# A change to a kernel

A Trainium2 kernel in raw Bass. Each change is traced through the code before it is run; then its result is given, and at the end why.

## The inputs

From the reference program:

~~~python
kernel_name = 'mk_hybrid_d1_jaxref_r4_a2e620'
~~~

The reference program's inputs, by name, type and shape:

~~~text
L0_attn_a_x: float32 [32, 512, 256]
L0_attn_a_causal_mask: bool [1, 1, 512, 512]
L0_attn_a_W_qkv: float32 [256, 768]
L0_attn_a_W_out: float32 [256, 256]
L0_attn_b_Wq: float32 [256, 256]
L0_attn_b_Wk: float32 [64, 256]
L0_attn_b_Wv: float32 [64, 256]
L0_attn_b_Wo: float32 [256, 256]
L0_attn_b_q_gain: float32 [16]
L0_attn_b_pair_mix: float32 [8, 2, 2]
L0_ffn_W1: float32 [1024, 256]
L0_ffn_b1: float32 [1024]
L0_ffn_W2: float32 [256, 1024]
L0_ffn_b2: float32 [256]
~~~

## The kernel

This version passes the check below. Parts that the changes do not touch are left out, as marked.

~~~python
from contextlib import ExitStack
import numpy as np
import concourse.bass as bass
from concourse import mybir
ALU = mybir.AluOpType
ACT = mybir.ActivationFunctionType
X = mybir.AxisListType.X
F32 = mybir.dt.float32
F32R = mybir.dt.float32r
BF16 = mybir.dt.bfloat16
P = 128
NSEQ, S, D = 32, 512, 256
NT = S // P
KB = D // P
H, HD = 16, 16
HB = H // KB
HV = HD + 1
VW = 2 * HD
FF = 4 * D
FB = FF // P
KVH = 4
REP = H // KVH
W = 64
# ... lines 24 to 30 stand in the diff
ROOT_SCALE = 0.375
# ... lines 32 to 38 stand in the diff
    COL[_name] = (_at, _at + _w)
    _at += _w
NCONST = _at
def constants():
    c = np.zeros((P, NCONST), np.float32)
    def put(name, value):
        c[:, COL[name][0]:COL[name][1]] = np.asarray(value, np.float32).reshape(P, -1)
# ... lines 46 to 48 left out
    head = np.repeat(np.arange(HB), HV)[None, :]
    put("heads", p // HD == head)
    put("parity", (p // HD) % 2 == np.arange(2)[None, :])
# ... lines 52 to 58 stand in the diff
    table = lambda a, b: np.concatenate([a, b], 1).reshape(NT, P, HD).transpose(1, 0, 2)
    put("cos", table(cos, cos))
    put("sin", table(sin, -sin))
    return c
def needed(value):
    return not isinstance(value, int) or value > 0
def build(nc, x, w_qkv, w_out, w_b, wo_b, gain, mix, w1, b1, w2, b2, const, out):
    with ExitStack() as ctx:
        def sb(name, shape, dt=F32):
            return ctx.enter_context(nc.sbuf_tensor(name, shape, dt))
        def sem(name):
            return ctx.enter_context(nc.semaphore(name))
        cst = sb("cst", [P, NCONST])
        C = {n: cst[:, a:b] for n, (a, b) in COL.items()}
        ident, causal = C["ident"], C["causal"]
        ident_b = sb("ident_b", [P, P], BF16)
# ... lines 75 to 81 stand in the diff
        wob_h, wob_l = (sb(f"wob_{n}", [P, 2, D], F32R) for n in "hl")
        w1t = sb("w1t", [P, KB, FF], F32R)
        w2t = sb("w2t", [P, FB, D], F32R)
# ... lines 85 to 113 left out
        at, ff = Norm("at_"), Norm("ff_")
# ... lines 115 to 124 left out
        a_qz = sb("a_qz", [P, KB, 2, S])
# ... lines 126 to 133 left out
        b_step = sb("b_step", [P, NT, H + KVH])
        b_rs = sb("b_rs", [P, NT, H + KVH])
        b_sq = a_eq[:, :, 0:QK]
# ... lines 137 to 146 stand in the diff
        b_nT = a_relu[:, 1].rearrange("p (r n) -> p r n", r=REP)
        b_m = sb("b_m", [P, 2, 2 * 4], F32R)
        b_den = sb("b_den", [P, H])
        b_y, b_yh, b_yl = a_y, a_yh, a_yl
        Q = [ctx.enter_context(nc.psum_tensor(f"Q{n}", [P, S], F32)) for n in range(4)]
        HID = [ctx.enter_context(nc.psum_tensor(f"HID{n}", [P, S], F32)) for n in range(2)]
        Y = [ctx.enter_context(nc.psum_tensor(f"Y{n}", [P, S], F32)) for n in range(2)]
# ... lines 154 to 159 left out
        gain_in, loaded_first, loaded, setup, rounded, abs_sums, setup_pe, thr_set, quantised, prepared, ones_set = (sem(n) for n in (
            "gain_loaded", "qkv_weights_loaded", "weights_loaded", "setup_steps", "weights_rounded", "abs_row_sums", "abs_sum_ready", "thresholds_ready",
            "quantise_steps", "weights_prepared", "constants_set"))
        pool_gate, dve_gate = sem("pool_gate"), sem("dve_gate")
        x_in, stored = sem("x_loaded"), sem("x_stored")
        f_h, f_rr, f_act, f_lo, f_w2, f_out = (sem(n) for n in (
            "f_hidden_ready", "f_relu_ready", "f_hi_ready", "f_lo_ready", "f_down_done", "f_added"))
        (a_vp, a_v_s, a_kn, a_kt_s, a_qk, a_eq_s, a_rq_s, a_ph, a_qz_s, a_sc0, a_sc1, a_sc2, a_sc3, a_sm, a_u, a_st, a_o, a_ne, a_nt, a_dn,
         a_yn, a_t, a_h, a_l, a_p, a_out) = (sem("a_" + n) for n in (
             "v_projected", "v_ready", "k_turned", "k_ready", "qk_projected", "q_exp", "q_relu",
             "phi_ready", "q_split_by_parity", "scores_rows_0", "scores_rows_1", "scores_rows_2", "scores_rows_3", "scores_masked", "state_summed",
             "state_ready", "numerators", "numerators_evacuated", "numerators_turned",
# ... lines 172 to 191 stand in the diff
        block = ctx.enter_context(nc.Block())
        N_LOADS = 10
# ... lines 194 to 269 left out
        def _(pe):
# ... lines 271 to 284 left out
            def norm_half(n, turn, hf, bank):
                pe.wait_ge(n.normed, turn * NT + 2 * hf + 2)
                for k in range(KB):
                    for t in range(2):
                        mm = pe.transpose(bank[:, k * D + t * P:k * D + (t + 1) * P],
                                          n.xn[:, 2 * hf + t, k * P:(k + 1) * P], ident)
                mm.then_inc(n.turned, 1)
# ... lines 292 to 302 stand in the diff
                    pe.wait_ge(f_act, own * FB + 3)
                else:
                    pe.wait_ge(f_act, (carry + 1) * FB)
                norm_half(at, turn, hf, HID[0])
            def f_norm(turn):
# ... lines 308 to 313 stand in the diff
                if fb == 0:
                    pe.wait_ge(ff.lo, turn * 2 + 2)
                if fb == (UPS - 2 if banks is ONE_HID else UPS - 1) and at_turn is not None:
                    pe.wait_ge(at.lo, at_turn * 2 + 2)
# ... lines 318 to 389 left out
            def program(guarded):
                def phase1(s):
# ... lines 392 to 394 left out
                    def up(fb):
                        f_up(own if fb < UPS else carry, fb, turn_b, ONE_HID)
                    def down(fb):
                        f_down(own if fb < DOWNS else carry, fb)
                    def own_norm():
                        if own is not None:
                            f_norm(own)
                    def next_norm(half):
                        at_half(turn_b, half, own, carry)
# ... lines 404 to 481 left out
                    def turn_y(ch):
                        pe.wait_ge(a_yn, a * NT + ch + 1)
                        for k in range(KB):
                            mm = pe.transpose(Q[2][:, k * P:(k + 1) * P], a_y[:, k * P:(k + 1) * P], ident)
                        mm.then_inc(a_t, 1)
                    def project(ch):
                        pe.wait_ge(a_l, a * NT + ch + 1)
                        three(Q[2][:, 0:D], lambda k: (a_yh[:, k, :], a_yl[:, k, :]),
                              lambda k: (wout_h[:, k, :], wout_l[:, k, :]), KB).then_inc(a_p, 1)
# ... lines 491 to 552 left out
                    down(3)
                def phase2(s):
                    b, n, own, carry = s.b, second_turn(s.b), first_turn(s.a), second_turn(s.c)
# ... lines 556 to 671 stand in the diff
                                mm = pe.transpose(Q[2][:, (2 * i + rp) * P:(2 * i + rp + 1) * P],
                                                  b_nT[:, 2 * rp + i], ident)
                        mm.then_inc(b_nt, 1)
                    def turn_y(t):
                        pe.wait_ge(b_yn, b * NT + t + 1)
# ... lines 677 to 679 left out
                    def project(t):
                        pe.wait_ge(b_l2, b * NT + t + 1)
                        three(Q[2][:, 0:D], lambda k: (b_yh[:, k, :], b_yl[:, k, :]),
                              lambda k: (wob_h[:, k, :], wob_l[:, k, :]), 2).then_inc(b_pp, 1)
                    if b is None:
# ... lines 685 to 687 left out
                        qk(s.next_a, 1)
# ... lines 689 to 751 stand in the diff
                qk(0, 0)
# ... lines 753 to 757 left out
        def _(act):
# ... lines 759 to 767 left out
            def norm_hi(n, turn, banks, halves=range(2)):
                for hf in halves:
                    act.wait_ge(n.turned, turn * 2 + hf + 1)
                    act.activation(n.xh[:, :, hf * D:(hf + 1) * D],
                                   banks[hf][:, :].rearrange("p (k n) -> p k n", k=KB), ACT.Copy).then_inc(n.hi, 1)
            def f_norm(turn):
                if needed(turn * FB):
                    act.wait_ge(f_h, turn * FB)
                norm_hi(ff, turn, HID)
# ... lines 777 to 803 left out
            def raw(b, t):
# ... lines 805 to 807 left out
                if needed(b * NT + t - 1):
# ... lines 809 to 816 stand in the diff
                def phase1(s):
                    a, own, carry = s.a, second_turn(s.c), first_turn(s.b)
                    def relu(fb):
                        turn = own if fb < UPS else carry
                        if turn is not None:
                            f_relu(turn, fb, ONE_HID)
                    def own_norm():
                        if own is not None:
                            f_norm(own)
                    def next_norm(half):
                        if s.b is not None:
                            norm_for_b(s, AT_HID, (half,))
# ... lines 829 to 895 left out
                def phase2(s):
                    b, own, carry = s.b, first_turn(s.a), second_turn(s.c)
                    def relu(fb):
# ... lines 899 to 938 stand in the diff
                                       Q[3][:, :].rearrange("p (e r q) -> p r e q", e=2, r=REP), ACT.Copy).then_inc(b_ne, 1)
                    def y_hi(t):
                        act.wait_ge(b_t2, b * NT + t + 1)
                        if needed(b * NT + t):
                            act.wait_ge(b_pp, b * NT + t)
                        act.activation(b_yh[:], Q[2][:, 0:D].rearrange("p (k n) -> p k n", k=2), ACT.Copy).then_inc(b_h2, 1)
# ... lines 945 to 950 left out
                    if s.a is not None:
# ... lines 952 to 998 stand in the diff
                steps(act, phase1, phase2)
            both_ways(act, program)
        @block.vector
        def _(dve):
            dve.wait_ge(gain_in, 16)
            dve.tensor_reduce(wide_f[:, 0:1], gains[:, 0:H], X, ALU.max, apply_absolute_value=True).then_inc(setup, 1)
# ... lines 1005 to 1013 left out
            def prepare_rest():
# ... lines 1015 to 1038 left out
                dve.tensor_scalar(thr[:, 0:2], thr[:, 0:2], 0.5, None, ALU.mult).then_inc(thr_set, 1)
                dve.wait_ge(ones_set, 5)
# ... lines 1041 to 1047 stand in the diff
            def norm_stats(n, turn, src, tiles):
                if tiles[0] == 0 and needed(turn * NT):
# ... lines 1050 to 1079 left out
            def f_norm_lo(turn):
                if turn is not None:
                    norm_lo(ff, turn, HID)
# ... lines 1083 to 1093 left out
            def finish_second(s):
                if s.c is not None:
                    f_finish(second_turn(s.c), x3, x3)
# ... lines 1097 to 1121 left out
            def program(guarded):
# ... lines 1123 to 1125 left out
                    def low(fb):
                        f_lo_part(own if fb < UPS else carry, fb)
                    def own_apply():
                        f_apply(own, x3)
                    def own_norm_lo():
                        f_norm_lo(own)
                    def next_stats():
                        if s.b is not None:
                            stats_for_b(s)
                    def next_apply():
                        if s.b is not None:
                            norm_apply(at, turn_b, x2)
                    def next_norm_lo(half):
                        if s.b is not None:
                            norm_lo(at, turn_b, AT_HID, (half,))
# ... lines 1141 to 1150 left out
                            dve.tensor_scalar(a_qz[:, m, e, :], a_qT[:, m, :], C["parity"][:, e:e + 1], None,
                                              ALU.mult).then_inc(a_qz_s, 1)
# ... lines 1153 to 1181 left out
                    def y_lo(ch):
                        dve.wait_ge(a_h, a * NT + ch + 1)
                        dve.tensor_tensor(a_yl[:], Q[2][:, 0:D].rearrange("p (k n) -> p k n", k=KB), a_yh[:],
                                          ALU.subtract).then_inc(a_l, 1)
# ... lines 1186 to 1248 left out
                def phase2(s):
                    b, own, carry = s.b, first_turn(s.a), second_turn(s.c)
                    turn_a = first_turn(s.next_a)
                    def low(fb):
# ... lines 1253 to 1260 stand in the diff
                    def next_apply():
                        if s.next_a is not None:
                            norm_apply(at, turn_a, x0)
                    def next_norm_lo(half):
                        if s.next_a is not None:
                            norm_lo(at, turn_a, AT_HID, (half,))
# ... lines 1267 to 1314 left out
                    def norm_qk(t):
# ... lines 1316 to 1318 left out
                        if needed(j - 1):
                            dve.wait_ge(b_lo, j - 1)
                        dve.tensor_tensor(b_qr[:, t % 2], b_qn[:, t % 2],
# ... lines 1322 to 1341 stand in the diff
                        dve.reciprocal(b_den[:], o[:, :, HD]).then_inc(b_dn, 1)
                        dve.wait_ge(b_dn, b * NT + t + 1)
                        if needed(b * NT + t):
                            dve.wait_ge(b_t2, b * NT + t)
                        dve.tensor_tensor(b_y[:].rearrange("p (h j) -> p h j", j=HD), o[:, :, 0:HD],
                                          b_den[:].unsqueeze(2).broadcast_to([P, H, HD]), ALU.mult).then_inc(b_yn, 1)
                    def y_lo(t):
                        dve.wait_ge(b_h2, b * NT + t + 1)
                        dve.tensor_tensor(b_yl[:], Q[2][:, 0:D].rearrange("p (k n) -> p k n", k=2), b_yh[:],
                                          ALU.subtract).then_inc(b_l2, 1)
# ... lines 1352 to 1371 left out
                    sums(3)
# ... lines 1373 to 1430 stand in the diff
                    residual(3)
# ... lines 1432 to 1441 left out
        def _(pool):
# ... lines 1443 to 1462 left out
            def root(tmp, chain, start, dst, ready):
# ... lines 1464 to 1474 left out
                last = pool.tensor_tensor(dst, y, u, ALU.mult)
# ... lines 1476 to 1483 left out
            def program(guarded):
# ... lines 1485 to 1520 left out
                quantise()
# ... lines 1522 to 1535 stand in the diff
        "w2": W2.T,
# ... lines 1537 to 1553 left out
~~~

## The check

Each version is built for the chip and then run in the instruction-level simulator with its race detector on. The run must end, and the outputs must be finite and agree with the reference within bounds. A version can fail by a data race, a semaphore race, a deadlock, NaN or inf, wrong values, a read of memory that it has not written, or a refusal by the build. The simulator fills memory that was never written with NaN and refuses most reads of bytes that still belong to an earlier tile.

## Change 1, to the kernel above

~~~diff
--- before.py
+++ after.py
@@ -24,7 +24,6 @@
 NBL = S // W
 QK = (H + KVH) * HD
 NB = QK + KVH * HD
-SLOT = 4 * HD
 LN_EPS, A_EPS, RMS_EPS, Q_EPS = 1e-5, 1e-6, 1e-6, 1e-5
 MASKED = -1e30
 BR = 32
@@ -32,7 +31,7 @@
 UPS, DOWNS = 5, 4
 ROOT_GUESS = 0x5F3759DF
 SAFE_SCORE = 40.0
-_WIDTHS = dict(ident=P, causal=P, heads=HB * HV, parity=2, qodd=P, qfirst=P,
+_WIDTHS = dict(ident=P, causal=P, heads=HB * HV, parity=2, qodd=P, qodd_rows=2 * P, qfirst_rows=2 * P, hot=2 * W,
                cos=NT * HD, sin=NT * HD)
 COL, _at = {}, 0
 for _name, _w in _WIDTHS.items():
@@ -52,7 +51,10 @@
     k, qq = np.arange(P)[:, None], np.arange(W)[None, :]
     odd = np.where(k < W, qq < k, k - W <= qq)
     put("qodd", np.where(np.tile(odd.T, (2, 1)), 0.0, MASKED))
-    put("qfirst", np.where(np.tile(((k < W) & (k <= qq)).T, (2, 1)), 0.0, MASKED))
+    row = (np.arange(P) % BR)[:, None] + BR * np.arange(2)[None, :]
+    put("qodd_rows", np.where(odd.T, 0.0, MASKED)[row])
+    put("qfirst_rows", np.where(((k < W) & (k <= qq)).T, 0.0, MASKED)[row])
+    put("hot", row[:, :, None] == np.arange(W))
     inv = (1.0 / np.float32(10000.0) ** (np.arange(0, HD, 2, dtype=np.float32) / HD)).astype(np.float32)
     ang = np.outer(np.arange(S, dtype=np.float32), inv)
     cos, sin = np.cos(ang).astype(np.float32), np.sin(ang).astype(np.float32)
@@ -75,7 +77,9 @@
         neg_ident = sb("neg_ident", [P, P], F32R)
         ident_r = sb("ident_r", [P, P], F32R)
         qmask = sb("qmask", [P, P], BF16)
-        qfirst = sb("qfirst", [P, P], BF16)
+        qodd_rows = sb("qodd_rows", [P, 2, P], BF16)
+        qfirst_rows = sb("qfirst_rows", [P, 2, P], BF16)
+        hot = sb("hot", [P, 2, W], BF16)
         wqkv_h, wqkv_l = (sb(f"wqkv_{n}", [P, KB, 3 * D], F32R) for n in "hl")
         wout_h, wout_l = (sb(f"wout_{n}", [P, KB, D], F32R) for n in "hl")
         wb_h, wb_l = (sb(f"wb_{n}", [P, KB, NB], F32R) for n in "hl")
@@ -137,10 +141,10 @@
         b_qn, b_rsn, b_qr = (a_s[:, 0].rearrange("p a n -> p (a n)")[:, n * 2 * QK:(n + 1) * 2 * QK].rearrange(
             "p (u h d) -> p u h d", u=2, h=H + KVH) for n in range(3))
         b_raw = a_s[:, 1].rearrange("p a n -> p (a n)")[:, 0:NT * QK].rearrange("p (t n) -> p t n", t=NT)
-        b_p = a_qz
-        b_qs = sb("b_qs", [P, 2, H, 4, HD], F32R)
-        b_ks = sb("b_ks", [P, 2, KVH, 4, HD], F32R)
-        b_qT = sb("b_qT", [P, 2, NBL, REP * W], F32R)
+        b_p = a_qz[:].rearrange("p k e n -> p (k e) n")
+        b_qs = sb("b_qs", [P, 2, H, 2, HD], F32R)
+        b_ks = sb("b_ks", [P, 2, 2, KVH, 2, HD], F32R)
+        b_qT = sb("b_qT", [P, NBL, REP * W], F32R)
         b_kT = sb("b_kT", [P, 2, S], F32R)
         b_v = sb("b_v", [P, NT, KVH, VW])
         b_vm = sb("b_vm", [P, NT, KVH, VW])
@@ -172,20 +176,18 @@
              "denominator_steps", "normalised", "y_transposed", "y_hi", "y_lo", "projected", "added"))
         a_sc = (a_sc0, a_sc1, a_sc2, a_sc3)
         (b_qkv, b_raw_s, b_sq_s, b_v_s, b_ss_s, b_ch, b_rs_s, b_vm_s, b_rot, b_ro, b_rc_s, b_qr_s, b_hi, b_lo, b_t, b_te, b_mm,
-         b_mx, b_s0, b_s1, b_ex, b_o, b_ne, b_nt, b_dn, b_yn, b_t2, b_h2, b_l2, b_pp, b_out) = (sem("b_" + n) for n in (
+         b_mx, b_s0, b_s1, b_s2, b_s3, b_ex, b_o, b_ne, b_nt, b_dn, b_yn, b_t2, b_h2, b_l2, b_pp, b_out) = (sem("b_" + n) for n in (
              "projected", "raw_ready", "squares", "v_ready", "sums_of_squares", "rstd_steps", "rstd_ready", "straddling_v_ready",
              "rotated", "sine_products", "cosine_products", "qk_normed", "stack_hi", "stack_lo", "qk_transposed", "qk_evacuated",
-             "scores_for_max", "max_ready", "scores_even_groups", "scores_odd_groups", "exp_ready", "numerators",
+             "scores_for_max", "max_ready", "scores_group_0", "scores_group_1", "scores_group_2", "scores_group_3", "exp_ready", "numerators",
              "numerators_evacuated", "numerators_turned", "denominators", "normalised",
              "y_transposed", "y_hi", "y_lo", "out_projected", "added"))
-        b_s = (b_s0, b_s1)
+        b_s = (b_s0, b_s1, b_s2, b_s3)
         AT_HID = (HID[0], HID[0])
-        A_SCORES = (Q[3], Q[0], Q[1], HID[1])
+        A_SCORES = B_SCORES = (Q[3], Q[0], Q[1], HID[1])
         ONE_HID, TWO_HID = (HID[0], HID[0]), (HID[0], HID[1])
         def turn_bank(t, j):
-            if t < 2:
-                return (Q[2], Q[3], Q[2])[j]
-            return HID[(t, t + 1, t)[j] % 2]
+            return Q[3] if j and t == 0 else Q[2]
         QK_ORDER = (2, 3, 0, 1)
         def table(name, t, lo, hi):
             return C[name].rearrange("p (t d) -> p t d", t=NT)[:, t, lo:hi].unsqueeze(1).broadcast_to([P, H + KVH, hi - lo])
@@ -292,11 +294,9 @@
             def norm_transpose(n, turn, banks):
                 for hf in range(2):
                     norm_half(n, turn, hf, banks[hf])
-            def at_half(turn, hf, own, carry, b=None):
+            def at_half(turn, hf, own, carry):
                 if turn is None:
                     return
-                if hf == 0 and b is not None:
-                    pe.wait_ge(b_te, b * 12 + 11)
                 if hf:
                     pe.wait_ge(at.lo, turn * 2 + 1)
                 elif own is not None:
@@ -308,6 +308,14 @@
                 if needed(turn * FB):
                     pe.wait_ge(f_act, turn * FB)
                 norm_transpose(ff, turn, HID)
+            def f_half(turn, hf):
+                if turn is None:
+                    return
+                if hf:
+                    pe.wait_ge(ff.lo, turn * 2 + 1)
+                elif needed(turn * FB):
+                    pe.wait_ge(f_act, turn * FB)
+                norm_half(ff, turn, hf, HID[0])
             def f_up(turn, fb, at_turn=None, banks=TWO_HID):
                 if turn is None:
                     return
@@ -556,116 +564,113 @@
                     a_done = NSEQ if s.a is None else s.a + 1
                     turn_a = first_turn(s.next_a)
                     def up(fb):
-                        if fb in (2, 3) and own is not None:
-                            pe.wait_ge(b_te, b * 12 + 3 * fb + 3)
-                        if fb == UPS and carry is not None:
-                            pe.wait_ge(a_sm, a_done * 16)
-                        f_up(own if fb < UPS else carry, fb, turn_a)
+                        f_up(own if fb < UPS else carry, fb, turn_a, ONE_HID)
                     def down(fb):
                         f_down(own if fb < DOWNS else carry, fb)
-                    def own_norm():
-                        if own is not None:
-                            f_norm(own)
+                    def own_norm(half):
+                        f_half(own, half)
                     def next_norm(half):
-                        at_half(turn_a, half, own, carry, b)
-                    def turn_qk(t, j):
-                        if j == 0:
-                            pe.wait_ge(b_lo, b * NT + t + 1)
-                        if j == 2:
-                            pe.wait_ge(b_te, b * 12 + 3 * t + 1)
-                        elif t == 0:
-                            if j == 0:
-                                pe.wait_ge(a_out, a_done * NT)
+                        at_half(turn_a, half, own, carry)
+                    def turn_q(t):
+                        pe.wait_ge(b_lo, b * NT + t + 1)
+                        if t == 0:
+                            pe.wait_ge(a_out, a_done * NT)
                         elif t == 1:
-                            pe.wait_ge(b_te, b * 12 + 3 - j)
-                        elif own is not None:
-                            pe.wait_ge(f_act, own * FB + t - 1 + j)
+                            pe.wait_ge(b_te, b * 8 + 1)
                         else:
-                            pe.wait_ge(f_act, (carry + 1) * FB)
-                        if t == 3 and j == 0:
-                            pe.wait_ge(b_te, b * 12 + 9)
-                        src = b_ks[:, t % 2] if j == 2 else b_qs[:, t % 2, 8 * j:8 * j + 8]
-                        src = src.rearrange("p h s d -> p (h s d)")
-                        for r in range(2 if j == 2 else REP):
-                            mm = pe.transpose(turn_bank(t, j)[:, r * P:(r + 1) * P].bitcast(F32R),
-                                              src[:, r * P:(r + 1) * P], ident_r[:])
+                            pe.wait_ge(b_out, b * NT + t - 1)
+                        for r in range(REP):
+                            mm = pe.transpose(turn_bank(t, 0)[:, r * P:(r + 1) * P].bitcast(F32R),
+                                              b_qs[:, t % 2, KVH * r:KVH * (r + 1)].rearrange("p h s d -> p (h s d)"), ident_r[:])
                         mm.then_inc(b_t, 1)
-                    def keys(bl, g2, gp, nk):
+                    def turn_k(t):
+                        if t:
+                            pe.wait_ge(b_te, b * 8 + 2 * t + 1)
+                        for m in range(2):
+                            mm = pe.transpose(turn_bank(t, 1)[:, m * P:(m + 1) * P].bitcast(F32R),
+                                              b_ks[:, t % 2, m].rearrange("p h s d -> p (h s d)"), ident_r[:])
+                        mm.then_inc(b_t, 1)
+                    def rows_of(g):
+                        return slice(BR * g, BR * g + BR)
+                    def keys(bl, g, m, nk):
                         at_key = max(bl - 1, 0) * W
-                        return b_kT[64 * g2:64 * g2 + 64, gp, at_key:at_key + nk]
-                    def for_max(bl, g2, nk):
-                        dst = Q[g2][:, 0:4 * nk].rearrange("p (u k) -> p u k", u=4)
-                        pe.matmul(dst, ident_b[:], qmask[:, P - nk:P].unsqueeze(1).broadcast_to([P, 4, nk]),
+                        return b_kT[rows_of(g), m, at_key:at_key + nk]
+                    def for_max(bl, g, nk):
+                        at_col = bl % 2 * REP * W
+                        dst = B_SCORES[g][:, at_col:at_col + 2 * nk].rearrange("p (u k) -> p u k", u=2)
+                        pe.matmul(dst, ident_b[:], qmask[:, P - nk:P].unsqueeze(1).broadcast_to([P, 2, nk]),
                                   start=True, stop=False, skip_group_check=True)
-                        for gp in range(2):
-                            for rp in range(2):
-                                mm = pe.matmul(dst[:, 2 * gp + rp, :],
-                                               b_qT[64 * g2:64 * g2 + 64, gp, bl, rp * P:(rp + 1) * P],
-                                               keys(bl, g2, gp, nk), start=False, stop=True, skip_group_check=True)
+                        for rp in range(2):
+                            for m in range(2):
+                                mm = pe.matmul(dst[:, rp, :], b_qT[rows_of(g), bl, rp * P:(rp + 1) * P],
+                                               keys(bl, g, m, nk), start=False, stop=True, skip_group_check=True)
                         mm.then_inc(b_mm, 1)
-                    def mask(bl, g2):
-                        rows = slice(W * g2, W * g2 + W)
-                        pe.matmul(Q[g2][:, :].rearrange("p (u q) -> p u q", u=8), (qmask if bl else qfirst)[rows, :],
-                                  ident_b[rows, rows].unsqueeze(1).broadcast_to([W, 8, W]),
-                                  start=True, stop=False, skip_group_check=True)
-                    def score(bl, g2, gp):
-                        return pe.matmul(Q[g2][:, gp * REP * W:(gp + 1) * REP * W], keys(bl, g2, gp, P),
-                                         b_qT[64 * g2:64 * g2 + 64, gp, bl, :],
+                    def mask(bl, g, m, blocks=1):
+                        n, at_col = blocks * REP, bl % 2 * REP * W
+                        table = qodd_rows if bl else qfirst_rows
+                        pe.matmul(B_SCORES[g][:, at_col:at_col + n * W].rearrange("p (u q) -> p u q", u=n),
+                                  table[rows_of(g), m, :], hot[rows_of(g), m, :].unsqueeze(1).broadcast_to([BR, n, W]),
+                                  start=(m == 0 and (guarded or bl % 2 == 0)), stop=False, skip_group_check=True)
+                    def score(bl, g, m):
+                        at_col = bl % 2 * REP * W
+                        return pe.matmul(B_SCORES[g][:, at_col:at_col + REP * W], keys(bl, g, m, P), b_qT[rows_of(g), bl, :],
                                          start=False, stop=not guarded, skip_group_check=True)
-                    def scores(bl):
-                        j = b * NBL + bl
-                        if bl % 2 == 0:
-                            pe.wait_ge(b_te, b * 12 + 3 * (bl // 2) + 3)
-                        if bl == 0:
+                    def scores(t):
+                        pe.wait_ge(b_te, b * 8 + 2 * t + 2)
+                        if t == 0:
                             pe.wait_ge(b_v_s, (b + 1) * NT)
-                        if not guarded:
-                            if bl:
-                                pe.wait_ge(b_ex, j * 2 - 1)
-                            mask(bl, 0)
-                            if bl:
-                                pe.wait_ge(b_ex, j * 2)
-                            mask(bl, 1)
-                            for gp in range(2):
-                                for g2 in range(2):
-                                    mm = score(bl, g2, gp)
-                                    if gp:
-                                        mm.then_inc(b_s[g2], 1)
+                        else:
+                            pe.wait_ge(b_ne, b * NT + t)
+                            pe.wait_ge(b_ex, (b * NT + t) * KVH)
+                        if guarded:
+                            for bl in (2 * t, 2 * t + 1):
+                                for g in range(KVH):
+                                    for_max(bl, g, W if bl == 0 else P)
+                                    pe.wait_ge(b_mx, (b * NBL + bl) * KVH + g + 1)
+                                    for m in range(2):
+                                        mask(bl, g, m)
+                                    for m in range(2):
+                                        score(bl, g, m)
+                                    for rp in range(2):
+                                        mm = pe.matmul(B_SCORES[g][:, bl % 2 * REP * W + rp * P:bl % 2 * REP * W + (rp + 1) * P],
+                                                       b_m[:, bl % 2, 2 * g + rp:2 * g + rp + 1].broadcast_to([P, P]),
+                                                       neg_ident[:], start=False, stop=True, skip_group_check=True)
+                                    if bl % 2:
+                                        mm.then_inc(b_s[g], 1)
                             return
-                        for g2 in range(2):
-                            if bl:
-                                pe.wait_ge(b_ex, j * 2 - 1 + g2)
-                            for_max(bl, g2, W if bl == 0 else P)
-                            pe.wait_ge(b_mx, j * 2 + g2 + 1)
-                            mask(bl, g2)
-                            for gp in range(2):
-                                score(bl, g2, gp)
-                            for u in range(4):
-                                mm = pe.matmul(Q[g2][:, u * P:(u + 1) * P],
-                                               b_m[:, bl % 2, 4 * g2 + u:4 * g2 + u + 1].broadcast_to([P, P]),
-                                               neg_ident[:], start=False, stop=True, skip_group_check=True)
-                            mm.then_inc(b_s[g2], 1)
-                    def numer(bl):
-                        t, e = divmod(bl, 2)
-                        if e == 0:
+                        for m in range(2):
                             if t:
-                                pe.wait_ge(b_ne, b * NT + t)
+                                for g in range(KVH):
+                                    mask(2 * t, g, m, 2)
                             else:
-                                pe.wait_ge(b_v_s, (b + 1) * NT)
-                                pe.wait_ge(b_te, b * 12 + 5)
-                            if t == 1:
-                                pe.wait_ge(b_vm_s, (b + 1) * 32)
-                        pe.wait_ge(b_ex, (b * NBL + bl + 1) * 2)
-                        v = b_v[:, t] if e or t == 0 else b_vm[:, t]
-                        for g in range(KVH):
-                            gp, g2 = divmod(g, 2)
-                            pe.matmul(Q[3][VW * g:VW * (g + 1), e * REP * W:(e + 1) * REP * W], v[:, g, :],
-                                      b_p[:, e, g2, gp * REP * W:(gp + 1) * REP * W],
-                                      start=(e == 0), stop=True, skip_group_check=True).then_inc(b_o, 1)
+                                for bl in range(2):
+                                    for g in range(KVH):
+                                        mask(bl, g, m)
+                        for bl in (2 * t, 2 * t + 1):
+                            for m in range(2):
+                                for g in range(KVH):
+                                    mm = score(bl, g, m)
+                                    if bl % 2 and m:
+                                        mm.then_inc(b_s[g], 1)
+                    def numer(t):
+                        pe.wait_ge(b_ex, (b * NT + t + 1) * KVH)
+                        if t == 0:
+                            pe.wait_ge(b_v_s, (b + 1) * NT)
+                        if t == 1:
+                            pe.wait_ge(b_vm_s, (b + 1) * 32)
+                        for e in range(2):
+                            v = b_v[:, t] if e or t == 0 else b_vm[:, t]
+                            for g in range(KVH):
+                                mm = pe.matmul(Q[3][VW * g:VW * (g + 1), e * REP * W:(e + 1) * REP * W], v[:, g, :],
+                                               b_p[:, g, e * REP * W:(e + 1) * REP * W],
+                                               start=(e == 0), stop=True, skip_group_check=True)
+                                if e:
+                                    mm.then_inc(b_o, 1)
                     def turn_numer(t):
                         pe.wait_ge(b_ne, b * NT + t + 1)
-                        if t == 0:
-                            pe.wait_ge(b_te, b * 12 + 6)
-                        if t:
+                        if t < NT - 1:
+                            pe.wait_ge(b_te, b * 8 + 2 * t + 4)
+                        else:
                             pe.wait_ge(b_out, b * NT + t)
                         for i in range(2):
                             for rp in range(2):
@@ -689,63 +694,52 @@
                         return
                     up(5)
                     down(4)
+                    turn_q(0)
+                    turn_k(0)
+                    down(5)
                     up(6)
+                    scores(0)
+                    turn_q(1)
+                    down(6)
                     up(7)
-                    turn_qk(0, 0)
-                    turn_qk(0, 1)
-                    down(5)
-                    turn_qk(0, 2)
-                    scores(0)
-                    down(6)
+                    turn_k(1)
+                    numer(0)
+                    down(7)
+                    own_norm(0)
                     scores(1)
-                    own_norm()
-                    turn_qk(1, 0)
-                    turn_qk(1, 1)
-                    down(7)
-                    turn_qk(1, 2)
-                    numer(0)
+                    turn_numer(0)
+                    own_norm(1)
+                    turn_y(0)
+                    up(0)
+                    project(0)
                     numer(1)
-                    up(0)
+                    turn_q(2)
+                    down(0)
+                    turn_k(2)
+                    up(1)
                     scores(2)
-                    turn_numer(0)
-                    up(1)
-                    turn_qk(2, 0)
-                    turn_y(0)
-                    scores(3)
-                    down(0)
-                    turn_qk(2, 1)
-                    turn_qk(2, 2)
-                    project(0)
-                    numer(2)
-                    numer(3)
-                    up(2)
-                    turn_qk(3, 0)
-                    scores(4)
                     turn_numer(1)
                     down(1)
-                    turn_qk(3, 1)
                     turn_y(1)
-                    scores(5)
-                    numer(4)
+                    up(2)
                     project(1)
-                    turn_qk(3, 2)
-                    numer(5)
-                    scores(6)
+                    numer(2)
+                    turn_q(3)
                     next_norm(0)
+                    turn_k(3)
+                    down(2)
+                    scores(3)
                     turn_numer(2)
+                    next_norm(1)
+                    turn_y(2)
+                    project(2)
+                    numer(3)
                     up(3)
-                    numer(6)
-                    turn_y(2)
-                    scores(7)
-                    down(2)
-                    project(2)
-                    next_norm(1)
-                    numer(7)
-                    down(3)
                     turn_numer(3)
-                    up(4)
                     qk(s.next_a, 0, b)
                     turn_y(3)
+                    down(3)
+                    up(4)
                     qk(s.next_a, 1, b)
                     project(3)
                 norm_transpose(at, 0, Q)
@@ -809,8 +803,8 @@
                     act.wait_ge(b_ss_s, b * NT + t - 1)
                 act.activation(b_sq[:, t % 2], Q[t % 2][:, 0:QK], ACT.Square).then_inc(b_sq_s, 1)
                 act.activation(b_raw[:, t], Q[t % 2][:, 0:QK], ACT.Copy).then_inc(b_raw_s, 1)
-                if t == 0 and needed(b * NBL):
-                    act.wait_ge(b_o, b * NBL * KVH)
+                if t == 0 and needed(b * NT):
+                    act.wait_ge(b_o, b * NT * KVH)
                 act.activation(b_v[:, t, :, 0:HD], Q[t % 2][:, QK:NB].rearrange("p (h j) -> p h j", h=KVH),
                                ACT.Copy).then_inc(b_v_s, 1)
             def program(guarded):
@@ -899,40 +893,41 @@
                         turn = own if fb < UPS else carry
                         if turn is not None:
                             f_relu(turn, fb)
-                    def own_norm():
+                    def own_norm(half):
                         if own is not None:
-                            f_norm(own)
+                            if half == 0 and needed(own * FB):
+                                act.wait_ge(f_h, own * FB)
+                            norm_hi(ff, own, AT_HID, (half,))
                     def next_norm(half):
                         if s.next_a is not None:
                             norm_for_a(s, AT_HID, (half,))
                     def stack_hi(t):
                         act.wait_ge(b_qr_s, b * NT + t + 1)
-                        if needed(b * 12 + 3 * t - 3):
-                            act.wait_ge(b_t, b * 12 + 3 * t - 3)
-                        act.activation(b_qs[:, t % 2, :, 0:2, :], b_qr[:, t % 2, 0:H, :].unsqueeze(2).broadcast_to([P, H, 2, HD]),
+                        if needed(b * NT + t - 1):
+                            act.wait_ge(b_t, b * 8 + 2 * t - 2)
+                        act.activation(b_qs[:, t % 2, :, 0, :], b_qr[:, t % 2, 0:H, :], ACT.Copy).then_inc(b_hi, 1)
+                        act.activation(b_ks[:, t % 2, 0], b_qr[:, t % 2, H:, :].unsqueeze(2).broadcast_to([P, KVH, 2, HD]),
                                        ACT.Copy).then_inc(b_hi, 1)
-                        act.activation(b_ks[:, t % 2, :, 0::2, :], b_qr[:, t % 2, H:, :].unsqueeze(2).broadcast_to([P, KVH, 2, HD]),
-                                       ACT.Copy).then_inc(b_hi, 1)
-                    def evacuate(t, j):
-                        if t == 0 and j == 0 and needed(b * NBL):
-                            act.wait_ge(b_s0, b * NBL)
-                            act.wait_ge(b_s1, b * NBL)
-                        act.wait_ge(b_t, b * 12 + 3 * t + j + 1)
-                        if j < 2:
-                            act.activation(b_qT[:, j, 2 * t:2 * t + 2, :].rearrange("p e (r q) -> p r e q", r=REP),
-                                           turn_bank(t, j)[:, :].rearrange("p (r e q) -> p r e q", r=REP, e=2), ACT.Copy).then_inc(b_te, 1)
-                        else:
-                            act.activation(b_kT[:, :, t * P:(t + 1) * P],
-                                           turn_bank(t, j)[:, 0:2 * P].rearrange("p (r n) -> p r n", r=2), ACT.Copy).then_inc(b_te, 1)
-                    def exps(bl):
-                        j = b * NBL + bl
-                        if needed(j - 1):
-                            act.wait_ge(b_o, (j - 1) * KVH)
-                        for g2 in range(2):
-                            act.wait_ge(b_s[g2], j + 1)
-                            act.activation(b_p[:, bl % 2, g2, :], Q[g2][:, :], ACT.Exp).then_inc(b_ex, 1)
+                    def evacuate_q(t):
+                        if t == 0 and needed(b * NT):
+                            for group in b_s:
+                                act.wait_ge(group, b * NT)
+                        act.wait_ge(b_t, b * 8 + 2 * t + 1)
+                        act.activation(b_qT[:, 2 * t:2 * t + 2, :].rearrange("p e (r q) -> p r e q", r=REP),
+                                       turn_bank(t, 0)[:, :].rearrange("p (r e q) -> p r e q", r=REP, e=2), ACT.Copy).then_inc(b_te, 1)
+                    def evacuate_k(t):
+                        act.wait_ge(b_t, b * 8 + 2 * t + 2)
+                        act.activation(b_kT[:, :, t * P:(t + 1) * P],
+                                       turn_bank(t, 1)[:, 0:2 * P].rearrange("p (m n) -> p m n", m=2), ACT.Copy).then_inc(b_te, 1)
+                    def exps(t):
+                        j = b * NT + t
+                        if needed(j):
+                            act.wait_ge(b_o, j * KVH)
+                        for g in range(KVH):
+                            act.wait_ge(b_s[g], j + 1)
+                            act.activation(b_p[:, g, :], B_SCORES[g][:, :], ACT.Exp).then_inc(b_ex, 1)
                     def evacuate_numer(t):
-                        act.wait_ge(b_o, (b * NBL + 2 * t + 2) * KVH)
+                        act.wait_ge(b_o, (b * NT + t + 1) * KVH)
                         if needed(b * NT + t):
                             act.wait_ge(b_nt, b * NT + t)
                         act.activation(b_nT.rearrange("p r (e q) -> p r e q", e=2),
@@ -952,47 +947,40 @@
                         raw(b, 3)
                     relu(5)
                     stack_hi(0)
+                    evacuate_q(0)
+                    evacuate_k(0)
                     relu(6)
-                    evacuate(0, 0)
-                    evacuate(0, 1)
-                    evacuate(0, 2)
+                    stack_hi(1)
+                    exps(0)
+                    evacuate_q(1)
                     relu(7)
-                    exps(0)
-                    stack_hi(1)
+                    evacuate_k(1)
+                    stack_hi(2)
+                    evacuate_numer(0)
+                    own_norm(0)
                     exps(1)
-                    own_norm()
-                    evacuate(1, 0)
-                    evacuate(1, 1)
-                    stack_hi(2)
-                    evacuate(1, 2)
-                    evacuate_numer(0)
+                    own_norm(1)
+                    y_hi(0)
                     relu(0)
+                    evacuate_numer(1)
+                    stack_hi(3)
+                    evacuate_q(2)
+                    evacuate_k(2)
+                    relu(1)
                     exps(2)
-                    relu(1)
-                    y_hi(0)
-                    evacuate(2, 0)
-                    stack_hi(3)
+                    y_hi(1)
+                    relu(2)
+                    evacuate_numer(2)
+                    evacuate_q(3)
+                    next_norm(0)
+                    evacuate_k(3)
                     exps(3)
-                    evacuate(2, 1)
-                    evacuate(2, 2)
-                    evacuate_numer(1)
-                    relu(2)
-                    evacuate(3, 0)
-                    exps(4)
-                    y_hi(1)
-                    evacuate(3, 1)
-                    exps(5)
-                    evacuate(3, 2)
-                    evacuate_numer(2)
-                    exps(6)
-                    next_norm(0)
+                    next_norm(1)
                     y_hi(2)
+                    evacuate_numer(3)
                     relu(3)
-                    exps(7)
-                    next_norm(1)
-                    evacuate_numer(3)
+                    y_hi(3)
                     relu(4)
-                    y_hi(3)
                 round_first()
                 norm_hi(at, 0, Q)
                 round_rest()
@@ -1041,7 +1029,9 @@
                 dve.tensor_copy(ident_b[:], ident).then_inc(prepared, 1)
                 dve.tensor_copy(ident_r[:], ident).then_inc(prepared, 1)
                 dve.tensor_scalar(neg_ident[:], ident, -1.0, None, ALU.mult).then_inc(prepared, 1)
-                dve.tensor_copy(qfirst[:], C["qfirst"]).then_inc(prepared, 1)
+                dve.tensor_copy(qfirst_rows[:], C["qfirst_rows"].rearrange("p (m k) -> p m k", m=2)).then_inc(prepared, 1)
+                dve.tensor_copy(qodd_rows[:], C["qodd_rows"].rearrange("p (m k) -> p m k", m=2)).then_inc(prepared, 1)
+                dve.tensor_copy(hot[:], C["hot"].rearrange("p (m q) -> p m q", m=2)).then_inc(prepared, 1)
                 dve.tensor_copy(qmask[:], C["qodd"]).then_inc(prepared, 1)
                 dve.tensor_scalar(share[:], ones_f[0:4 * BR, :], 1.0 / BR, None, ALU.mult).then_inc(prepared, 1)
                 dve.tensor_scalar(gains[:, 0:H], gains[:, 0:H], HD ** -0.5 * ROOT_SCALE, None, ALU.mult).then_inc(prepared, 1)
@@ -1253,8 +1243,9 @@
                         f_lo_part(own if fb < UPS else carry, fb)
                     def own_apply():
                         f_apply(own, x1)
-                    def own_norm_lo():
-                        f_norm_lo(own)
+                    def own_norm_lo(half):
+                        if own is not None:
+                            norm_lo(ff, own, AT_HID, (half,))
                     def next_stats():
                         if s.next_a is not None:
                             stats_for_a(s)
@@ -1322,20 +1313,20 @@
                                           b_rs[:, t, :].unsqueeze(2).broadcast_to([P, H + KVH, HD]), ALU.mult).then_inc(b_qr_s, 1)
                     def stack_lo(t):
                         dve.wait_ge(b_hi, (b * NT + t + 1) * 2)
-                        dve.tensor_tensor(b_qs[:, t % 2, :, 2:4, :], b_qr[:, t % 2, 0:H, :].unsqueeze(2).broadcast_to([P, H, 2, HD]),
-                                          b_qs[:, t % 2, :, 0:2, :], ALU.subtract)
-                        dve.tensor_tensor(b_ks[:, t % 2, :, 1::2, :], b_qr[:, t % 2, H:, :].unsqueeze(2).broadcast_to([P, KVH, 2, HD]),
-                                          b_ks[:, t % 2, :, 0::2, :], ALU.subtract).then_inc(b_lo, 1)
+                        dve.tensor_tensor(b_qs[:, t % 2, :, 1, :], b_qr[:, t % 2, 0:H, :], b_qs[:, t % 2, :, 0, :], ALU.subtract)
+                        dve.tensor_tensor(b_ks[:, t % 2, 1], b_qr[:, t % 2, H:, :].unsqueeze(2).broadcast_to([P, KVH, 2, HD]),
+                                          b_ks[:, t % 2, 0], ALU.subtract).then_inc(b_lo, 1)
                     def maxima(bl):
                         nk = W if bl == 0 else P
-                        j = b * NBL + bl
-                        if needed(j - 1):
-                            dve.wait_ge(b_s0, j - 1)
-                            dve.wait_ge(b_s1, j - 1)
-                        for g2 in range(2):
-                            dve.wait_ge(b_mm, j * 2 + g2 + 1)
-                            dve.tensor_reduce(b_m[:, bl % 2, 4 * g2:4 * g2 + 4],
-                                              Q[g2][:, 0:4 * nk].rearrange("p (u k) -> p u k", u=4), X, ALU.max).then_inc(b_mx, 1)
+                        at_col = bl % 2 * REP * W
+                        if needed(b * NT + bl // 2):
+                            for group in b_s:
+                                dve.wait_ge(group, b * NT + bl // 2)
+                        for g in range(KVH):
+                            dve.wait_ge(b_mm, (b * NBL + bl) * KVH + g + 1)
+                            dve.tensor_reduce(b_m[:, bl % 2, 2 * g:2 * g + 2],
+                                              B_SCORES[g][:, at_col:at_col + 2 * nk].rearrange("p (u k) -> p u k", u=2), X,
+                                              ALU.max).then_inc(b_mx, 1)
                     def normalise(t):
                         o = Q[2][:, :].rearrange("p (h j) -> p h j", j=VW)
                         dve.wait_ge(b_nt, b * NT + t + 1)
@@ -1373,58 +1364,55 @@
                     low(5)
                     stack_lo(0)
                     rotate(1)
+                    roots(1)
                     low(6)
-                    roots(1)
                     cosines(2)
                     norm_qk(1)
-                    own_apply()
                     if guarded:
                         maxima(0)
+                        maxima(1)
                     stack_lo(1)
+                    own_apply()
                     low(7)
                     rotate(2)
                     norm_qk(2)
-                    if guarded:
-                        maxima(1)
-                    own_norm_lo()
-                    finish_second(s)
                     stack_lo(2)
                     cosines(3)
+                    own_norm_lo(0)
                     if guarded:
                         maxima(2)
+                        maxima(3)
+                    finish_second(s)
                     normalise(0)
+                    own_norm_lo(1)
                     rotate(3)
+                    y_lo(0)
+                    norm_qk(3)
                     low(0)
-                    norm_qk(3)
-                    y_lo(0)
+                    residual(0)
                     stack_lo(3)
+                    next_stats()
                     low(1)
                     if guarded:
-                        maxima(3)
-                    residual(0)
-                    next_stats()
-                    if guarded:
                         maxima(4)
+                        maxima(5)
                     normalise(1)
                     y_lo(1)
-                    if guarded:
-                        maxima(5)
+                    next_apply()
                     residual(1)
-                    next_apply()
+                    low(2)
+                    next_norm_lo(0)
                     if guarded:
                         maxima(6)
+                        maxima(7)
                     normalise(2)
-                    low(2)
-                    next_norm_lo(0)
                     y_lo(2)
+                    next_norm_lo(1)
                     f2_stats(0)
-                    low(3)
-                    if guarded:
-                        maxima(7)
                     residual(2)
                     f2_stats(1)
-                    next_norm_lo(1)
                     normalise(3)
+                    low(3)
                     f2_stats(2)
                     y_lo(3)
                     low(4)
@@ -1522,14 +1510,14 @@
                 steps(pool, phase1, phase2)
             both_ways(pool, program)
 def arrays_of(x, W_qkv, W_out, Wq, Wk, Wv, Wo, q_gain, pair_mix, W1, b1, W2, b2):
-    wq = Wq.T.reshape(D, 2, 2, REP, HD).transpose(0, 1, 3, 2, 4).reshape(D, D)
+    wq = Wq.T.reshape(D, KVH, REP, HD).transpose(0, 2, 1, 3).reshape(D, D)
     return {
         "x": x,
         "w_qkv": W_qkv,
         "w_out": W_out.reshape(KB, 4, 2, HD, D).transpose(1, 0, 2, 3, 4).reshape(D, D),
         "w_b": np.concatenate([wq, Wk.T, Wv.T], 1),
         "wo_b": Wo.T.reshape(KVH, 2, 2, HD, D).transpose(2, 1, 0, 3, 4).reshape(2, P, D),
-        "gain": q_gain.reshape(2, 2, REP).transpose(0, 2, 1).reshape(H),
+        "gain": q_gain.reshape(KVH, REP).T.reshape(H),
         "mix": np.repeat(pair_mix.reshape(KVH, 2, 4).transpose(1, 0, 2).reshape(H // 2, 4), HD, axis=0),
         "w1": W1.T,
         "b1": b1.reshape(FB, P).T,
~~~

### Trace

1. Hunks in order.
 - `SLOT` goes. Constants `qfirst` (128) becomes `qodd_rows` (256), `qfirst_rows` (256) and `hot` (128).
 - SBUF: bf16 `qodd_rows`, `qfirst_rows`, `hot`; smaller `b_qs`, `b_qT`; reshaped `b_ks`; `b_p` is a four-group view of `a_qz`.
 - Semaphores: `b_s2`, `b_s3` added. `B_SCORES = (Q[3], Q[0], Q[1], HID[1])`; `turn_bank` gives Q[3] for (t=0, keys), else Q[2].
 - PE: `at_half` loses its `b_te` wait; `f_half` is added; phase 2 `up` takes `ONE_HID`; turns, scores and numerators become per row tile t; new order.
 - ACT: `raw`, `own_norm`, `stack_hi`, evacuations, `exps`; new order.
 - DVE: two more `prepared` increments, `own_norm_lo(half)`, `stack_lo`, `maxima`; new order.
 - Host: `wq` and `gain` permuted.

2. Constants and space. `row` is [128,2] with values 0..63; `np.where(odd.T, ...)` is [64,128], so indexing gives [128,2,128], 256 columns. `hot` gives [128,2,64], 128 columns. Bytes per partition: constants +2048, bf16 tables +1024, `b_qs` 8192 to 4096, `b_qT` 16384 to 8192, `b_ks` stays 2048. The total shrinks.

3. Mask arithmetic. For group g, m=0 covers queries 0..31 and m=1 covers 32..63, through `table[rows_of(g), m, :]` against `hot[rows_of(g), m, :]`. Each query picks exactly one mask row. Operands start at 0/32/64/96 on both sides. In the unguarded path at t=0, bl=0 m=0 has `start=True`, bl=1 has `start=False` in columns 256..511 of the same bank, whose bits are clear, so it overwrites. At t≥1 one start covers 512 columns. The has_written rules in the Trainium skill's PSUM page are kept.

4. Split contraction. A group's 32 rows hold high 16 and low 16 of q (`b_qs[..., 0, :]` and `[..., 1, :]`); `b_ks` m=0 holds high twice, m=1 low twice. Two products give (qh+ql)(kh+kl). The host order puts heads of one r together over KVH, matching `b_qs[:, t % 2, KVH * r:KVH * (r + 1)]`. This closes.

5. `prepared` gains two increments. Do its waiters count correctly? The waits are in left-out lines, so nothing is concluded.

6. Counts per b: `b_t` and `b_te` 8, each `b_s` 4, `b_ex` 16, `b_o` 16, `b_mm` and `b_mx` 32. Trip b=0, t=0: `turn_q(0)` makes b_t 1, `turn_k(0)` 2; `evacuate_q` waits 1, `evacuate_k` waits 2, b_te reaches 2, and `scores(0)` waits 2. `exps(0)` waits each `b_s[g]` at 1 and makes b_ex 4; `numer(0)` waits 4; b_o reaches 4 and `evacuate_numer(0)` waits 4. For t=3: `scores(3)` waits b_te 8, b_ne 3, b_ex 12. These agree.

7. Is there a cycle? `turn_q(1)` needs b_lo 2, from DVE `stack_lo(1)`, which needs ACT `stack_hi(1)`, placed before `exps(0)` and needing `norm_qk(1)`, which follows `low(6)`; `relu(6)` is before `stack_hi(1)`. `turn_q(2)` needs b_out 1 from `residual(0)`, after `low(0)`, and PE has issued `up(0)` and `project(0)`. `stack_hi(3)` needs b_t 4, met by `turn_k(1)`. No cycle appears up to `scores(2)`.

8. Q[3] now holds both group 0 scores and numerators. `numer(t)` waits for all four exps of t; `scores(t)` for t≥1 waits `b_ne` at t. Closed by `pe.wait_ge(b_ne, b * NT + t)`. `b_p` has one buffer: `exps(t)` waits `b_o` at j*4, after the previous numerators. Closed. Q[2] for `turn_q(2)`: `residual(0)` has read the projection, by b_out.

9. HID[1] now belongs to scores of group 3, so the FFN must leave it. PE does: `f_up(own if fb < UPS else carry, fb, turn_a, ONE_HID)`. Does ACT follow? The phase 2 context lines stay `turn = own if fb < UPS else carry` and `f_relu(turn, fb)`, without banks, while phase 1 passes `f_relu(turn, fb, ONE_HID)`. The body of `f_relu` is left out. Its default can still be fixed: before the change, phase 2 PE used `f_up`'s printed default `banks=TWO_HID`, and the same unchanged ACT call had to read the banks those hidden rows were in, or that version could not pass. So `f_relu(turn, fb)` reads both HID banks alternately, while PE now writes only HID[0]. Half of the blocks are taken from HID[1], odd fb with the natural alternation. Those are scores, not hidden rows: wrong data already.

10. Are those HID[1] reads at least ordered against score writes? fb=5: PE `scores(0)` waits b_te 2, and `relu(5)` precedes both evacuations on ACT, so ordered. fb=7: `scores(1)` waits b_ne, from `evacuate_numer(0)` after `relu(7)`; ordered.
 fb=1: ACT order is `evacuate_q(2)`, `evacuate_k(2)`, `relu(1)`, `exps(2)`. PE order is `turn_k(2)`, `up(1)`, `scores(2)`. `scores(2)` waits b_te at b*8+6 (from `evacuate_k(2)`), b_ne at b*4+2 and b_ex at b*16+8. All come from ACT instructions before `relu(1)`. Its unguarded branch then issues `mask(4, 3, 0, 2)` into `B_SCORES[3]`, HID[1], all 512 columns. `relu(1)` becomes ready on the completion of `up(1)`, at the same moment. Nothing orders that read with the write. The PSUM page of the Trainium skill says a TensorE write and a ScalarE read of one bank and quadrant at once is `PSUM_COLLISION`.

11. Does the guarded branch differ? There, group 3's `for_max` follows a `b_mx` wait on DVE `maxima(4)`, which stands after `low(1)`, so it is probably ordered. Which branch runs rests on left-out score limits; the unguarded race needs no unusual timing.

12. Remaining places. `own_norm` halves both use HID[0] through `f_half`, `AT_HID` on ACT and DVE, guarded by `ff.lo`. `next_norm(1)` precedes `up(3)`, agreeing with the `UPS - 2` wait. `relu(3)` reads HID[1] after `exps(3)`, stale scores again.

13. Weighing. The bank mismatch between `f_up(..., ONE_HID)` and `f_relu(turn, fb)` is firm given the earlier version's pass. It yields wrong values at the final comparison, but the unordered pair in HID[1], `relu(1)` against `scores(2)`, is met during the run and a race detector should stop there first. Wrong values are the second choice if only the guarded branch runs or an end comparison is all that notices. The forecast is a data race on HID[1].

Verdict before the run: it fails with a data race (chance of passing: 5 in 100).

### Result

The version failed with a data race.

~~~text
PsumBankConflict: PSUM bank conflict (core 0): Activation READ(HID1) and the earlier PE WRITE(HID1) both use PSUM bank 5, partitions 0-31, and nothing orders them: the earlier instruction is PE instruction #724 and engine Activation is only synchronized with PE instructions through #704.
Prior Instruction I-5659 :  PE Matmult out=[dt.float32@HID1_set+256:[[512, 128], [1, 256]]] in=[dt.float32r@b_qT_set+197888:[[2048, 32], [1, 256]], dt.float32r@b_kT_set+98560:[[1024, 32], [1, 128]]] start_tensor_calc=False stop_tensor_calc=True tile_size=(32, 128) tile_position=(96, 0) 
Current Instruction I-9730 : ACT Activation wait:S[f_down_done]>=8 out=[dt.float32@f_r_set+512:[[1024, 128], [1, 512]]] in=[dt.float32@HID1_set:[[512, 128], [1, 512]], dt.float32@b1c_set+1:[[8, 128], [1, 1]], 1, 0] func=ActivationFunctionType.Relu  update:S[f_relu_ready]++1
~~~

## Why change 1 failed

Another version passed the same check. Against the failing version:

~~~diff
--- before.py
+++ after.py
@@ -892,7 +892,7 @@
                     def relu(fb):
                         turn = own if fb < UPS else carry
                         if turn is not None:
-                            f_relu(turn, fb)
+                            f_relu(turn, fb, ONE_HID)
                     def own_norm(half):
                         if own is not None:
                             if half == 0 and needed(own * FB):
~~~

Change 1 moves the phase 2 up-projection to one bank, `f_up(own if fb < UPS else carry, fb, turn_a, ONE_HID)`, and gives HID[1] to group 3 through `B_SCORES`. The phase 2 ACT call stays `f_relu(turn, fb)`, so ReLUs of odd `fb` still read HID[1].

The message names the pair. Its reader takes bias `b1c_set+1` and all 512 columns of HID1, so `fb` = 1. Its writer I-5659 has tile position 96 (g=3). The `b_qT` offset 197888 = 96·2048 + 5·256 gives block 5, and the `b_kT` offset 98560 = 96·1024 + 256 gives m=0. That is `score(5, 3, 0)` in `scores(2)`. Its `stop=True` marks the unguarded branch.

On ACT, `relu(1)` stands after `evacuate_k(2)`. On PE, `up(1)` precedes `scores(2)`, whose waits are met by ACT instructions before `relu(1)`. ACT is synchronized with PE only through #704, while the writer is #724.

The repair `f_relu(turn, fb, ONE_HID)` makes ACT read HID[0], where the hidden rows are. It is a cure.

The deciding rule is that two engines may not use one PSUM bank and quadrant unordered. It comes from the message and the Trainium skill's PSUM page. A chip would be harmed: a collision corrupts reads, and even without one the ReLU would take scores for hidden rows.

The trace in hindsight. The forecast was right, for the real cause. Steps 9 and 10 decided it: step 9 found the PE and ACT banks disagreeing, and step 10 placed `relu(1)` against `scores(2)` in HID[1]. Step 10 named `mask(4, 3, 0, 2)`, while the message names a later write of the same call, `score(5, 3, 0)`.



Step 9 inferred the default banks of `f_relu` from the earlier pass, because its body is left out. The message confirms that `fb` = 1 read HID1. Step 5 rested on left-out `prepared` waits, and step 11 left open which branch runs. The message shows the unguarded one, and the other version's pass shows that the `prepared` counts did not fail this check. The guarded order in step 11 was not run in isolation.

To carry over. When a change narrows the PSUM banks that a producer writes and hands the freed bank to other work, check that every consumer's bank argument, defaults included, changed with it. Then check what orders each remaining read of the freed bank with its new writer.
